# A change to a kernel

A Trainium2 kernel in raw Bass. Each change is traced through the code before it is run; then its result is given, and at the end why.

## The inputs

From the reference program:

~~~python
kernel_name = 'mk_early_fusion_d1_tok_img1024_r4_64d3b9'
~~~

The reference program's inputs, by name, type and shape:

~~~text
x: float32 [8, 512, 256, 4]
txt: float32 [8, 77, 256]
L0_tok_weight: float32 [256, 4]
L0_tok_weighted_sum: float32 [256, 256]
L0_attn_in_proj_weight: float32 [768, 256]
L0_attn_in_proj_bias: float32 [768]
L0_attn_logit_scale: float32 [16, 1, 1]
L0_attn_head_scale: float32 [16, 1, 1]
L0_attn_out_w: float32 [256, 256]
L0_attn_out_b: float32 [256]
L0_ffn_gamma1: float32 [256]
L0_ffn_Wq: float32 [256, 256]
L0_ffn_bq: float32 [256]
L0_ffn_Wdown: float32 [256, 64]
L0_ffn_bdown: float32 [64]
L0_ffn_Wup: float32 [64, 512]
L0_ffn_bup: float32 [512]
L0_ffn_Wo: float32 [256, 256]
L0_ffn_bo: float32 [256]
L0_ffn_gamma2: float32 [256]
L0_ffn_Wg: float32 [256, 8]
L0_ffn_bg: float32 [8]
L0_ffn_We: float32 [8, 256, 256]
~~~

## The kernel

This version passes the check below. Parts that the changes do not touch are left out, as marked.

~~~python
import concourse.bass as bass
from concourse import mybir
from contextlib import ExitStack
F32 = mybir.dt.float32
BF16 = mybir.dt.bfloat16
F16 = mybir.dt.float16
U32 = mybir.dt.uint32
I32 = mybir.dt.int32
ALU = mybir.AluOpType
ACT = mybir.ActivationFunctionType
AX = mybir.AxisListType
P = 128
B = 8
N_IMG, N_TXT = 512, 77
D = 256
KC = D // P
H, HD = 16, 16
FX = D * 4
XC = FX // P
IMG_TILES = N_IMG * B // P
TOKENS = (N_IMG + N_TXT) * B
TILES = -(-TOKENS // P)
TAIL = TOKENS - (TILES - 1) * P
LAT = 64
E = 8
BIG = float(2 ** 120)
RSQRT_MAGIC = 0x5F3759DF
LN_EPS, RMS_EPS = 1e-5, 1e-6
MEAN, RS, NM, RR = range(4)
NR = MEAN
XB = 6
XT = 3
MIX = 4
MIX0 = 3
HEAD = range(TILES - 2, TILES + 1)
AHEAD = 4
WS = 256.0
NBIAS = 3 * D + D + D + D + E
BC = -(-NBIAS // P)
def wait(eng, sem, value):
    if not isinstance(value, int) or value > 0:
        eng.wait_ge(sem, value)
def settle(eng, sem):
    eng.wait_ge(sem, 1)
def tiles_in_order(eng, body, back, ahead, unroll=2, last_ahead=None, start=None, then=None):
    first = -(-(back + 1) // unroll) * unroll
    turns = (TILES - (last_ahead or ahead) - first) // unroll
    for i in range(-ahead if start is None else start, first):
        body(i, i % unroll)
    with eng.Fori(first // unroll, first // unroll + turns) as g:
        for p in range(unroll):
            body(g * unroll + p, p)
    for i in range(first + unroll * turns, TILES + back):
        body(i, i % unroll)
        if then:
            then(i)
def in_tail(head, i):
    if i in HEAD:
        turn = i - HEAD[-1] - 1
        head(turn, turn % 2)
def real(i, k):
    return not isinstance(i, int) or 0 <= i + k < TILES
def build(nc, x, txt, wst_in, w_rep, in_w, logit, head, out_w, g1, wq, wd, bd, wu, bu, bv, bo, bq, bg,
          wo, g2, wg, we, biases, bscale_c, ident_c, amask_c, fmask_c, out):
    with ExitStack() as ctx, ExitStack() as phase1:
        def sb(name, shape, dt=F32, stack=ctx):
            return stack.enter_context(nc.sbuf_tensor(name, shape, dt))
        def halves(name, shape):
            return sb(name + "_h", shape, F16), sb(name + "_l", shape, F16)
        def sem(name):
            return ctx.enter_context(nc.semaphore(name))
        h_all = sb("h_all", [P, TILES, D])
        cf_all = sb("cf_all", [P, TILES, 4])
        ident = sb("ident", [P, P])
        inw_h, inw_l = halves("inw", [P, KC, 3 * D])
        outw_h, outw_l = halves("outw", [P, KC, D])
# ... lines 77 to 80 left out
        wo_h, wo_l = halves("wo", [P, KC, D])
# ... lines 82 to 96 left out
        neghalf = sb("neghalf", [P, TILES])
        onehalf = sb("onehalf", [P, 2 * H])
        ln_eps = sb("ln_eps", [P, 1])
        rms_eps = sb("rms_eps", [P, 1])
# ... lines 101 to 120 left out
        def sb1(name, shape, dt=F32):
            return sb(name, shape, dt, phase1)
        def halves1(name, shape):
            return sb1(name + "_h", shape, F16), sb1(name + "_l", shape, F16)
# ... lines 125 to 154 left out
        bank = [ctx.enter_context(nc.psum_tensor(f"bank{n}", [P, 512], F32)) for n in range(8)]
        def product(dst, a_h, a_l, b_h, b_l, chunks, start=True, stop=True):
            for c in range(chunks):
                nc.tensor.matmul(dst, a_h(c), b_h(c), start=start and c == 0, stop=False)
                nc.tensor.matmul(dst, a_h(c), b_l(c), start=False, stop=False)
                last = nc.tensor.matmul(dst, a_l(c), b_h(c), start=False, stop=stop and c == chunks - 1)
            return last
        def rows_times(dst, t_h, t_l, w_h, w_l, bias=None):
            last = product(dst, lambda c: t_h[:, c, :], lambda c: t_l[:, c, :], w_h, w_l, KC, stop=bias is None)
            if bias is not None:
                last = nc.tensor.matmul(dst, ones3[:, :], brow[:, bias], start=False, stop=True)
            return last
# ... lines 167 to 206 left out
        WU_AT, TXT_AT, BIAS_AT, LS_AT, BVEC_AT, ENTRY = 19, 5, 13, 20, 22, 25
# ... lines 208 to 212 left out
         a_shift, a_guess, a_qk, a_qkt, a_s, a_max, a_sub, a_exp, a_prt, a_av, a_rsum,
         a_on, a_onps, a_onh, a_onl, a_out, a_h, half_ready, a_st, a_mv, a_keep, p_newton, p_rn, p_kpad, p_bias,
         bvec_ps, bvec_ready) = map(sem, names)
        b_xt, b_qk, b_v, b_s, b_o, b_ot, b_out = bank[0], (bank[1], bank[7]), *bank[2:7]
        def attn_pe(pe):
            def sums(i, p, half):
                if not real(i, -1):
                    return
                if half == 0:
                    settle(pe, c_in)
                    pe.wait_ge(a_prt, i)
                    pe.wait_ge(a_v, i)
                for h in range(half * 8, half * 8 + 8):
                    for j in range(4):
                        q = slice(32 * j, 32 * j + 32)
                        last = nc.tensor.matmul(b_o[q, h * 17:h * 17 + 17], pr_t[1 - p][q, h, :],
                                                vaug[1 - p][q, h, :], start=True, stop=True)
                if half == 1:
                    last.then_inc(a_av, 1)
            def scores(pairs):
                for pair in pairs:
                    for j in range(4):
                        q = slice(32 * j, 32 * j + 32)
                        last = nc.tensor.matmul(b_s[q, pair * 64:pair * 64 + 64], q_t[q, pair, :], k_t[q, pair, :],
                                                start=False, stop=True, skip_group_check=True)
                return last
            def body(i, p):
                if real(i, 0):
                    pe.wait_ge(a_qkt, i + 1)
                    wait(pe, a_sub, i)
                    nc.tensor.matmul(b_s[:, :], am[:, 0:P], am[:, P:], start=True, stop=True,
                                     skip_group_check=True)
                    scores(range(0, 4))
                if real(i, 0):
                    scores(range(4, 8)).then_inc(a_s, 1)
                if real(i, -2):
                    pe.wait_ge(a_onl, i - 1)
                    wait(pe, a_h, i - 2)
                    if isinstance(i, int) and i == 2:
                        pe.wait_ge(bvec_ready, 1)
                    rows_times(b_out[:, 0:D], on_h, on_l, lambda c: outw_h[:, c, :], lambda c: outw_l[:, c, :]).then_inc(a_out, 1)
                if real(i, 1):
                    pe.wait_ge(a_xtl, i + 2)
                    wait(pe, a_v, i + 1)
                    rows_times(b_v[:, 0:D], *xt[1 - p], lambda c: inw_h[:, c, 2 * D:3 * D],
                               lambda c: inw_l[:, c, 2 * D:3 * D]).then_inc(a_vm, 1)
                if real(i, 3):
                    pe.wait_ge(a_xn, i + 4)
                    wait(pe, a_xtl, i + 3)
                    for c in range(KC):
                        last = nc.tensor.transpose(b_xt[:, c * P:(c + 1) * P], xn[:, c * P:(c + 1) * P], ident[:, :])
                    last.then_inc(a_xnps, 1)
                sums(i, p, 0)
                sums(i, p, 1)
                if real(i, 2):
                    pe.wait_ge(a_xtl, i + 3)
                    wait(pe, a_qk, i + 1)
                    rows_times(b_qk[p][:, :], *xt[p], lambda c: inw_h[:, c, 0:2 * D],
                               lambda c: inw_l[:, c, 0:2 * D], slice(0, 2 * D)).then_inc(a_qkm, 1)
                if real(i, -1):
                    pe.wait_ge(a_on, i)
                    for c in range(KC):
                        last = nc.tensor.transpose(b_ot[:, c * P:(c + 1) * P],
                                                   on[:, :, :].rearrange("p h d -> p (h d)")[:, c * P:(c + 1) * P],
                                                   ident[:, :])
                    last.then_inc(a_onps, 1)
            return body
        def attn_act(act):
            def body(i, p, part=None):
                if real(i, 3) and part != 1:
                    settle(act, tokw_ready)
                    wait(act, a_xnps, i + 3)
                    at = bass.ds(i + 3, 1)
                    nc.scalar.activation(xn[:, :], h_all[:, at, :].squeeze(1), ACT.Identity,
                                         bias=cf_all[:, at, NM:NM + 1].squeeze(1),
                                         scale=cf_all[:, at, RS:RS + 1].squeeze(1)).then_inc(a_xn, 1)
                if part == 0:
                    return
                if real(i, 0):
                    act.wait_ge(a_sub, i + 1)
                    wait(act, a_prt, i)
                    nc.scalar.activation(pr[:, :, :], sc[:, :, :], ACT.Exp).then_inc(a_exp, 1)
                if real(i, -2):
                    settle(act, tokw_ready)
                    act.wait_ge(a_mv, i - 1)
                    nc.scalar.activation(cf_all[:, bass.ds(i - 2, 1), 0:2].squeeze(1), mv[:, :], ACT.Copy).then_inc(a_keep, 1)
                if real(i, 2):
                    act.wait_ge(a_qkm, i + 3)
                    wait(act, a_ss, i + 2)
                    nc.scalar.activation(sq[:, :, :], b_qk[p][:, :], ACT.Square, scale=1.0 / WS).then_inc(a_sq, 1)
                    wait(act, p_kpad, i + 1)
                    nc.scalar.activation(kr[p][:, :], b_qk[p][:, D:2 * D], ACT.Copy, scale=1.0 / WS).then_inc(a_qkr, 1)
                if real(i, 3):
                    act.wait_ge(a_xnps, i + 4)
                    wait(act, a_vm, i + 2)
                    nc.scalar.activation(xt[1 - p][0][:, :, :], b_xt[:, 0:D], ACT.Copy).then_inc(a_xth, 1)
                if real(i, -1):
                    act.wait_ge(a_onps, i)
                    wait(act, a_out, i - 1)
                    nc.scalar.activation(on_h[:, :, :], b_ot[:, 0:D], ACT.Copy).then_inc(a_onh, 1)
                if real(i, 1):
                    act.wait_ge(a_vm, i + 2)
                    wait(act, a_av, i)
                    nc.scalar.activation(vaug[1 - p][:, :, 0:HD], b_v[:, 0:D], ACT.Copy, scale=1.0 / WS).then_inc(a_v, 1)
            return body
        def attn_dve(dve):
            s3 = b_s[:, :].rearrange("p (h m) -> p h m", h=H)
            o3 = b_o[:, 0:H * 17].rearrange("p (h d) -> p h d", d=17)
            def body(i, p):
                if real(i, 0):
                    dve.wait_ge(a_s, i + 1)
                    nc.vector.tensor_reduce(smax[:, :], s3, AX.X, ALU.max).then_inc(a_max, 1)
                if real(i, -2):
                    settle(dve, tokw_ready)
                    dve.wait_ge(a_out, i - 1)
                    dve.wait_ge(p_bias, i - 1)
                    hi = h_all[:, bass.ds(i - 2, 1), :].squeeze(1)
                    nc.vector.scalar_tensor_tensor(out=hi, in0=b_out[:, 0:D], scalar=1.0 / WS, in1=hi,
                                                   op0=ALU.mult, op1=ALU.add).then_inc(a_h, 1)
                if real(i, 0):
                    dve.wait_ge(a_max, i + 1)
# ... lines 334 to 366 left out
                if real(i, 2):
# ... lines 368 to 375 left out
                    dve.wait_ge(a_shift, i + 3)
                    nc.vector.tensor_scalar(rn[:, :].bitcast(I32), shifted[:, :].bitcast(I32), -1.0,
                                            float(RSQRT_MAGIC - (1 << 22)), ALU.mult, ALU.add).then_inc(a_guess, 1)
                if real(i, -1):
                    dve.wait_ge(a_onh, i)
                    wait(dve, a_out, i - 1)
                    nc.vector.tensor_tensor(on_l[:, :, :], b_ot[:, 0:D], on_h[:, :, :], ALU.subtract).then_inc(a_onl, 1)
                if real(i, 3):
                    dve.wait_ge(a_xth, i + 4)
                    nc.vector.tensor_tensor(xt[1 - p][1][:, :, :], b_xt[:, 0:D], xt[1 - p][0][:, :, :],
                                            ALU.subtract).then_inc(a_xtl, 1)
            return body
        def attn_pool(pool):
            def body(i, p):
                if real(i, 2):
                    n = 11 * (i + 2)
                    for k in range(3):
                        for m, (o, a, b, op) in enumerate(((rt, rn, rn, ALU.mult), (rt, rt, half_ss, ALU.mult),
                                                           (rt, onehalf, rt, ALU.subtract), (rn, rn, rt, ALU.mult))):
                            if k == 0 and m == 0:
                                pool.wait_ge(a_guess, i + 3)
                            else:
                                pool.wait_ge(p_newton, n + 4 * k + m)
                            step = nc.gpsimd.tensor_tensor(o[:, :], a[:, :], b[:, :], op)
                            step.then_inc(p_newton if (k, m) != (2, 3) else p_rn, 1)
                    raw = kr[p]
                    settle(pool, consts_ready)
                    pool.wait_ge(a_qkr, i + 3)
                    pool.wait_ge(p_rn, i + 3)
                    wait(pool, a_qkt, i + 2)
                    nc.gpsimd.tensor_tensor(kpad[:, :, 0:4:3, :], raw[:, :].rearrange("p (a s d) -> p a s d", s=2, d=HD),
                                            rn[:, H:].rearrange("p (a s) -> p a s", s=2).unsqueeze(3).to_broadcast([P, 8, 2, HD]),
                                            ALU.mult).then_inc(p_kpad, 1)
                if real(i, 1):
                    if isinstance(i, int) and i == -1:
                        pool.wait_ge(bvec_ready, 1)
                    settle(pool, consts_ready)
                    pool.wait_ge(a_xn, i + 2)
                    hi = h_all[:, bass.ds(i + 1, 1), :].squeeze(1)
                    nc.gpsimd.tensor_tensor(hi, hi, bvec[:, :], ALU.add).then_inc(p_bias, 1)
            return body
# ... lines 417 to 542 left out
                nc.gpsimd.tensor_scalar(gain["head"][:, :], headw[:, :], WS, None, ALU.mult).then_inc(gains_ready, 1)
# ... lines 544 to 645 left out
            def _(pe):
                def mix(i):
                    pe.wait_ge(lo_ready, i + 1)
                    if i >= MIX:
                        pe.wait_ge(h_ready, i - MIX + 1)
                    t_h, t_l = x_t[i % XT]
                    for c in range(XC):
                        if i == 0 and c % 2 == 0:
                            pe.wait_ge(tokw_ready, c // 2 + 1)
                        last = product(bank[MIX0 + i % MIX][:, 0:D], lambda _: t_h[:, c, :], lambda _: t_l[:, c, :],
                                       lambda _: tokw_h[:, c, :], lambda _: tokw_l[:, c, :], 1,
                                       start=c == 0, stop=c == XC - 1)
                    last.then_inc(mix_done, 1)
                attn = attn_pe(pe)
                for i in range(IMG_TILES):
                    mix(i)
                    if i == BVEC_AT:
                        pe.wait_ge(bv_ready, 2)
                        pe.wait_ge(brow_in, 16 * 3)
                        pe.wait_ge(w_lo, attn_pieces)
                        rows_times(bank[7][:, 0:D], bv_h, bv_l, lambda c: outw_h[:, c, :], lambda c: outw_l[:, c, :],
                                   slice(3 * D, 4 * D)).then_inc(bvec_ps, 1)
                    if i == ENTRY:
                        pe.wait_ge(c_in, 16 * 3)
                        attn(-3, 1)
                    if i == ENTRY + 3:
                        attn(-2, 0)
# ... lines 673 to 678 left out
        pr = sb("pr", [P, 16, 32])
        pr_t = [sb(f"pr_t{p}", [P, 16, 32]) for p in range(2)]
        rsum = sb("rsum", [P, H])
        on = sb("on", [P, H, HD])
        on_h, on_l = halves("on_t", [P, KC, P])
        mv3 = sb("mv3", [P, 2])
        cf = sb("cf", [P, 4])
        vtmp = sb("vtmp", [P, 1])
        ms = sb("ms", [P, 1])
        mse = sb("mse", [P, 1])
        ms2 = sb("ms2", [P, 1])
        x1 = sb("x1", [P, D])
# ... lines 691 to 695 left out
        of = sb("of", [P, H, 32])
# ... lines 697 to 710 left out
        res = sb("res", [P, D])
        p_mv, p_var, p_rs, p_ms, p_mse, p_rms, p_rr, p_all = (
            sem(n) for n in ("p_mv", "p_var", "p_rs", "p_ms", "p_mse", "p_rms", "p_rr", "p_all"))
        def ffn_coefficients(pool, j):
            at = bass.ds(j, 1)
            nc.gpsimd.tensor_copy(mv3[:, :], cf_all[:, at, 0:2].squeeze(1)).then_inc(p_mv, 1)
            pool.wait_ge(p_mv, j + 1)
            nc.gpsimd.tensor_tensor(vtmp[:, :], mv3[:, 1:2], ln_eps[:, :], ALU.add).then_inc(p_var, 1)
            wait(pool, p_all, j)
            pool.wait_ge(p_var, j + 1)
            nc.gpsimd.tensor_tensor(cf[:, RS:RS + 1], vtmp[:, :], neghalf[:, 0:1], ALU.pow).then_inc(p_rs, 1)
            settle(pool, consts_ready)
            pool.wait_ge(p_rs, j + 1)
            nc.gpsimd.tensor_scalar(ms[:, :], mv3[:, 1:2], cf[:, RS:RS + 1], cf[:, RS:RS + 1], ALU.mult, ALU.mult)
            nc.gpsimd.tensor_scalar(cf[:, NM:NM + 1], mv3[:, 0:1], cf[:, RS:RS + 1], -1.0, ALU.mult,
                                    ALU.mult).then_inc(p_ms, 1)
            pool.wait_ge(p_ms, j + 1)
            nc.gpsimd.tensor_tensor(mse[:, :], ms[:, :], rms_eps[:, :], ALU.add).then_inc(p_mse, 1)
            pool.wait_ge(p_mse, j + 1)
            nc.gpsimd.tensor_tensor(ms2[:, :], mse[:, :], neghalf[:, 0:1], ALU.pow).then_inc(p_rms, 1)
            pool.wait_ge(p_rms, j + 1)
            nc.gpsimd.tensor_tensor(cf[:, NR:NR + 1], ms2[:, :], cf[:, NM:NM + 1], ALU.mult)
            nc.gpsimd.tensor_tensor(cf[:, RR:RR + 1], ms2[:, :], cf[:, RS:RS + 1], ALU.mult).then_inc(p_rr, 1)
            settle(pool, consts_ready)
            pool.wait_ge(p_rr, j + 1)
            nc.gpsimd.tensor_copy(cf_all[:, at, :], cf[:, :].unsqueeze(1)).then_inc(p_all, 1)
# ... lines 737 to 741 left out
         f_s, f_max, f_sub, f_exp, f_prt, f_av, f_of, f_rsum, f_on, f_onps, f_onh, f_onl,
         f_wo, f_x2, f_ss2, f_logit, f_h2ps, f_h2h, f_h2l, f_gate, f_gmax, f_gexp, f_grec,
         f_gmul, f_we, f_comb, f_acc, f_x1, p_x1, p_hx2, p_t2, p_r2, p_latl, out_done) = map(sem, names)
        b_turn, b_q, b_kv, b_we, b_s3, b_o3, b_hn = bank[0], bank[1], bank[2], bank[3:5], bank[5], bank[6], bank[7]
        b_down, b_gate, b_wo = b_turn[:, D:D + P], b_q[:, D:D + E], b_hn[:, 0:D]
        EP = 2
        STEPS = E // EP
        def ffn_pe(pe):
            def experts(i, p, s):
                if real(i, -2):
                    wait(pe, f_comb, (i - 2) * STEPS + s - 1)
                    rows_times(b_we[s % 2][:, :], *h2_t[p], lambda c: we_h[:, c, s * EP:(s + 1) * EP, :],
                               lambda c: we_l[:, c, s * EP:(s + 1) * EP, :]).then_inc(f_we, 1)
            def scores(pairs):
                for pair in pairs:
                    for j in range(4):
                        q = slice(32 * j, 32 * j + 32)
                        last = nc.tensor.matmul(b_s3[q, pair * 32:pair * 32 + 32],
                                                fq_t[q, 2 * pair:2 * pair + 2, :].rearrange("r t h -> r (t h)"),
                                                kv_t[q, :, 2 * pair:2 * pair + 2],
                                                start=False, stop=True, skip_group_check=True)
                return last
            def sums(pairs, p):
                for pair in pairs:
                    for j in range(4):
                        q = slice(32 * j, 32 * j + 32)
                        last = nc.tensor.matmul(b_o3[q, pair * 32:pair * 32 + 32], v48[p][q, pair, 16:48],
                                                pr_t[0][q, pair, :], start=True, stop=True)
                return last
            def body(i, p):
                if real(i, 0):
                    pe.wait_ge(f_qt, i + 1)
                    nc.tensor.matmul(b_s3[:, :], fm[:, 0:P], fm[:, P:], start=True, stop=True,
                                     skip_group_check=True)
                    scores(range(0, 8))
                if real(i, -1):
                    pe.wait_ge(f_on, i)
                    wait(pe, f_h2l, i - 1)
                    if real(i, 0):
                        pe.wait_ge(f_lat, i + 1)
                    for c in range(KC):
                        last = nc.tensor.transpose(b_turn[:, c * P:(c + 1) * P],
                                                   on[:, :, :].rearrange("p h d -> p (h d)")[:, c * P:(c + 1) * P],
                                                   ident[:, :])
                    last.then_inc(f_onps, 1)
                if real(i, 1):
                    pe.wait_ge(f_htl, i + 2)
# ... lines 789 to 792 left out
                    scores(range(8, 16)).then_inc(f_s, 1)
                experts(i, p, 0)
                if real(i, 1):
                    wait(pe, f_onl, i)
                    product(b_down, lambda c: wd_h[:, c, :], lambda c: wd_l[:, c, :], lambda c: hn_h[:, c, :],
                            lambda c: hn_l[:, c, :], KC).then_inc(f_down, 1)
                experts(i, p, 1)
                if real(i, -1):
                    pe.wait_ge(f_onl, i)
                    rows_times(b_wo, on_h, on_l, lambda c: wo_h[:, c, :], lambda c: wo_l[:, c, :]).then_inc(f_wo, 1)
                if real(i, 1):
                    pe.wait_ge(p_latl, i + 2)
                    wait(pe, f_kvt, i + 1)
                    nc.tensor.matmul(b_kv[:, :], lat_h[:, :], wu_c[:, :], start=True, stop=False)
                    nc.tensor.matmul(b_kv[:, :], lat_l[:, :], wu_b[:, :], start=False, stop=True).then_inc(f_kv, 1)
                if real(i, 0):
                    settle(pe, c_in)
                    pe.wait_ge(f_prt, i + 1)
                    wait(pe, f_of, i)
                    sums(range(0, 8), p)
                experts(i, p, 2)
                if real(i, 0):
                    sums(range(8, 16), p).then_inc(f_av, 1)
# ... lines 816 to 831 left out
                    rows_times(b_gate, *h2_t[1 - p], lambda c: wg_h[:, c, :], lambda c: wg_l[:, c, :]).then_inc(f_gate, 1)
            return body
        def ffn_act(act):
            def body(i, p):
                if real(i, -1):
                    act.wait_ge(f_onps, i)
                    wait(act, f_wo, i - 1)
                    nc.scalar.activation(on_h[:, :, :], b_turn[:, 0:D], ACT.Copy).then_inc(f_onh, 1)
                if real(i, 1):
                    act.wait_ge(f_q, i + 2)
                    wait(act, f_qpad, i + 1)
# ... lines 843 to 847 left out
                if real(i, 1):
# ... lines 849 to 851 left out
                    nc.scalar.activation(lat_h[:, :], b_down, ACT.Identity, bias=bd_s[:, :], scale=1.0 / WS)
                    nc.scalar.activation(lat[:, :], b_down[0:LAT, :], ACT.Identity, bias=bd_s[0:LAT, :],
                                         scale=1.0 / WS).then_inc(f_lat, 1)
                if real(i, -1):
                    act.wait_ge(f_x2, i)
                    wait(act, p_t2, i - 1)
                    nc.scalar.activation(junk[:, :], x2[:, :], ACT.Square, scale=WS * D ** -0.5,
# ... lines 859 to 890 left out
        def ffn_dve(dve):
            def combine(i, p, s):
                if not real(i, -2):
                    return
                dve.wait_ge(f_we, (i - 2) * STEPS + s + 1)
                if s == 0:
                    dve.wait_ge(f_gmul, i - 1)
                    dve.wait_ge(p_hx2, i - 1)
                else:
                    dve.wait_ge(f_comb, (i - 2) * STEPS + s)
                for k in range(EP):
                    e = s * EP + k
                    if k:
                        dve.wait_ge(f_acc, (i - 2) * STEPS + s + 1)
                    if e == E - 1:
                        wait(dve, out_done, (i - 2) * 16)
                    op = nc.vector.scalar_tensor_tensor(
                        out=(res if e == E - 1 else acc)[:, :], in0=b_we[s % 2][:, k * D:(k + 1) * D],
                        scalar=gate[p][:, e:e + 1], in1=(acc if e else hx2[p])[:, :], op0=ALU.mult, op1=ALU.add)
                    op.then_inc(f_comb if k else f_acc, 1)
            def body(i, p):
                if real(i, -1):
                    dve.wait_ge(f_onh, i)
                    nc.vector.tensor_tensor(on_l[:, :, :], b_turn[:, 0:D], on_h[:, :, :], ALU.subtract).then_inc(f_onl, 1)
                if real(i, 0):
                    dve.wait_ge(f_s, i + 1)
                    s3 = b_s3[:, :].rearrange("p (h m) -> p h m", m=32)
# ... lines 918 to 923 left out
                if real(i, 0):
                    dve.wait_ge(f_exp, i + 1)
                    wait(dve, f_av, i)
                    nc.vector.transpose(pr_t[0][:, :, :], pr[:, :, :]).then_inc(f_prt, 1)
                combine(i, p, 1)
                if real(i, -1):
                    dve.wait_ge(f_wo, i)
# ... lines 931 to 942 left out
                if real(i, 1):
                    nc.vector.transpose(v48[1 - p][:, :, 0:32],
                                        kv_t[:, :, :].rearrange("r g (p t) -> r p g t", t=2)).then_inc(f_qt, 1)
                combine(i, p, 2)
                if real(i, 0):
                    dve.wait_ge(f_av, i + 1)
                    nc.vector.transpose(of[:, :, :], b_o3[:, :].rearrange("r (t h) -> r h t", h=H)).then_inc(f_of, 1)
                    dve.wait_ge(f_of, i + 1)
                    nc.vector.reciprocal(rsum[:, :], of[:, :, HD:HD + 1]).then_inc(f_rsum, 1)
                if real(i, -1):
                    dve.wait_ge(f_h2h, i)
                    nc.vector.tensor_tensor(h2_t[1 - p][1][:, :, :], b_turn[:, 0:D], h2_t[1 - p][0][:, :, :],
                                            ALU.subtract).then_inc(f_h2l, 1)
                if real(i, 0):
                    dve.wait_ge(f_rsum, i + 1)
                    wait(dve, f_onps, i)
                    nc.vector.tensor_tensor(on[:, :, :], of[:, :, 0:HD], rsum[:, :].unsqueeze(2).to_broadcast([P, H, HD]),
                                            ALU.mult).then_inc(f_on, 1)
                if real(i, 2):
                    dve.wait_ge(f_hth, i + 3)
# ... lines 963 to 979 left out
        def ffn_pool(pool):
            def body(i, p):
                if real(i, 1):
                    pool.wait_ge(f_qraw, i + 2)
                    wait(pool, f_qt, i + 1)
                    nc.gpsimd.tensor_tensor(qpad[:, :, 0:HD], qraw[:, :].rearrange("p (h d) -> p h d", d=HD),
                                            bq_s[:, :].rearrange("p (h d) -> p h d", d=HD), ALU.add).then_inc(f_qpad, 1)
                if real(i, 1):
                    pool.wait_ge(f_lat, i + 2)
                    wait(pool, f_kv, i + 1)
                    nc.gpsimd.tensor_tensor(lat_l[0:LAT, :], lat[:, :], lat_h[0:LAT, :], ALU.subtract).then_inc(p_latl, 1)
                if real(i, -1):
                    pool.wait_ge(f_ss2, i)
                    nc.gpsimd.tensor_tensor(t2[:, :], ss2[:, :], rms_ws[:, :], ALU.add).then_inc(p_t2, 1)
                    pool.wait_ge(p_t2, i)
                    wait(pool, f_gmul, i - 2)
                    nc.gpsimd.tensor_tensor(r2[1 - p][:, :], t2[:, :], neghalf[:, 0:1], ALU.pow).then_inc(p_r2, 1)
                    settle(pool, consts_ready)
                    wait(pool, f_acc, (i - 3) * STEPS + 1)
                    nc.gpsimd.tensor_tensor(hx2[1 - p][:, :], h_all[:, bass.ds(i - 1, 1), :].squeeze(1), x2[:, :],
                                            ALU.add).then_inc(p_hx2, 1)
                if real(i, 0):
                    pool.wait_ge(f_x1, i + 1)
                    wait(pool, f_x2, i)
                    nc.gpsimd.tensor_tensor(x1b[:, :], x1[:, :], bo_s[:, :], ALU.add).then_inc(p_x1, 1)
                if real(i, AHEAD) and real(i, 0):
                    ffn_coefficients(pool, i + AHEAD)
            return body
        with nc.Block() as block:
            @block.tensor
            def _(pe):
                head = ffn_pe(pe)
                tiles_in_order(pe, attn_pe(pe), 2, 3, start=-1, then=lambda i: in_tail(head, i))
            @block.scalar
            def _(act):
                head = ffn_act(act)
                tiles_in_order(act, attn_act(act), 2, 3, start=-1, then=lambda i: in_tail(head, i))
            @block.vector
            def _(dve):
                head = ffn_dve(dve)
                tiles_in_order(dve, attn_dve(dve), 2, 3, start=-1, then=lambda i: in_tail(head, i))
            @block.gpsimd
            def _(pool):
                coefficients(pool, early, IMG_TILES)
                head = ffn_pool(pool)
                def then(i):
                    k = i + 1 - HEAD[0]
                    for j in range(2 * k, 2 * k + 2):
                        if 0 <= j < AHEAD:
                            pool.wait_ge(a_keep, j + 1)
                            ffn_coefficients(pool, j)
                    in_tail(head, i)
                tiles_in_order(pool, attn_pool(pool), 2, 3, start=-1, then=then)
        with nc.Block() as block:
            @block.tensor
            def _(pe):
                tiles_in_order(pe, ffn_pe(pe), 2, 3, start=0)
            @block.scalar
            def _(act):
                tiles_in_order(act, ffn_act(act), 2, 3, start=0)
            @block.vector
            def _(dve):
                tiles_in_order(dve, ffn_dve(dve), 2, 3, start=0)
            @block.gpsimd
            def _(pool):
                tiles_in_order(pool, ffn_pool(pool), 2, 3, last_ahead=AHEAD, start=0)
            @block.sync
            def _(sp):
                with sp.Fori(0, TILES - 1) as i:
                    sp.wait_ge(f_comb, (i + 1) * STEPS)
                    sp.dma_start(out[bass.ds(i * P, P), :], res[:, :]).then_inc(out_done, 16)
                sp.wait_ge(f_comb, TILES * STEPS)
                sp.dma_start(out[(TILES - 1) * P:TOKENS, :], res[0:TAIL, :]).then_inc(out_done, 16)
                sp.wait_ge(out_done, TILES * 16)
def kernel(**inputs):
# ... lines 1055 to 1058 left out
    def rows(t):
        return np.ascontiguousarray(np.swapaxes(t, 0, 1)).reshape(t.shape[0] * t.shape[1], -1)
    def columns(v):
        return v.reshape(KC, P).T
# ... lines 1063 to 1088 left out
    for name, v in arrays.items():
        put[f"in_{name}"] = np.ascontiguousarray(v)
        args[name] = nc.dram_tensor(f"in_{name}", v.shape, mybir.dt.from_np(v.dtype), kind="ExternalInput").ap()
    out = nc.dram_tensor("out", (TOKENS, D), F32, kind="ExternalOutput").ap()
# ... lines 1093 to 1097 left out
~~~

## The check

Each version is built for the chip and then run in the instruction-level simulator with its race detector on. The run must end, and the outputs must be finite and agree with the reference within bounds. A version can fail by a data race, a semaphore race, a deadlock, NaN or inf, wrong values, a read of memory that it has not written, or a refusal by the build. The simulator fills memory that was never written with NaN and refuses most reads of bytes that still belong to an earlier tile.

## Change 1, to the kernel above

~~~diff
--- before.py
+++ after.py
@@ -32,7 +32,7 @@
 XT = 3
 MIX = 4
 MIX0 = 3
-HEAD = range(TILES - 2, TILES + 1)
+HEAD = range(TILES - 4, TILES + 2)
 AHEAD = 4
 WS = 256.0
 NBIAS = 3 * D + D + D + D + E
@@ -42,7 +42,7 @@
         eng.wait_ge(sem, value)
 def settle(eng, sem):
     eng.wait_ge(sem, 1)
-def tiles_in_order(eng, body, back, ahead, unroll=2, last_ahead=None, start=None, then=None):
+def tiles_in_order(eng, body, back, ahead, unroll=2, last_ahead=None, start=None, tail=None):
     first = -(-(back + 1) // unroll) * unroll
     turns = (TILES - (last_ahead or ahead) - first) // unroll
     for i in range(-ahead if start is None else start, first):
@@ -51,13 +51,20 @@
         for p in range(unroll):
             body(g * unroll + p, p)
     for i in range(first + unroll * turns, TILES + back):
-        body(i, i % unroll)
-        if then:
-            then(i)
-def in_tail(head, i):
-    if i in HEAD:
-        turn = i - HEAD[-1] - 1
+        if tail:
+            tail(i)
+        else:
+            body(i, i % unroll)
+def in_tail(body, head, i):
+    p, turn = i % 2, i - HEAD[0] - 3
+    if i not in HEAD:
+        body(i, p)
+    elif turn < 0:
+        body(i, p)
         head(turn, turn % 2)
+    else:
+        body(i, p, 2)
+        head(turn, turn % 2, lambda: body(i, p, 3))
 def real(i, k):
     return not isinstance(i, int) or 0 <= i + k < TILES
 def build(nc, x, txt, wst_in, w_rep, in_w, logit, head, out_w, g1, wq, wd, bd, wu, bu, bv, bo, bq, bg,
@@ -213,7 +220,8 @@
          a_shift, a_guess, a_qk, a_qkt, a_s, a_max, a_sub, a_exp, a_prt, a_av, a_rsum,
          a_on, a_onps, a_onh, a_onl, a_out, a_h, half_ready, a_st, a_mv, a_keep, p_newton, p_rn, p_kpad, p_bias,
          bvec_ps, bvec_ready) = map(sem, names)
-        b_xt, b_qk, b_v, b_s, b_o, b_ot, b_out = bank[0], (bank[1], bank[7]), *bank[2:7]
+        b_xt, b_qk, b_v, b_s, b_o, b_ot = bank[0], (bank[1], bank[7]), *bank[2:6]
+        b_out = b_ot[:, D:2 * D]
         def attn_pe(pe):
             def sums(i, p, half):
                 if not real(i, -1):
@@ -236,7 +244,18 @@
                         last = nc.tensor.matmul(b_s[q, pair * 64:pair * 64 + 64], q_t[q, pair, :], k_t[q, pair, :],
                                                 start=False, stop=True, skip_group_check=True)
                 return last
-            def body(i, p):
+            def turned(i):
+                if real(i, -1):
+                    pe.wait_ge(a_on, i)
+                    wait(pe, a_h, i - 1)
+                    for c in range(KC):
+                        last = nc.tensor.transpose(b_ot[:, c * P:(c + 1) * P],
+                                                   on[:, :, :].rearrange("p h d -> p (h d)")[:, c * P:(c + 1) * P],
+                                                   ident[:, :])
+                    last.then_inc(a_onps, 1)
+            def body(i, p, part=None):
+                if part == 3:
+                    return turned(i)
                 if real(i, 0):
                     pe.wait_ge(a_qkt, i + 1)
                     wait(pe, a_sub, i)
@@ -250,7 +269,7 @@
                     wait(pe, a_h, i - 2)
                     if isinstance(i, int) and i == 2:
                         pe.wait_ge(bvec_ready, 1)
-                    rows_times(b_out[:, 0:D], on_h, on_l, lambda c: outw_h[:, c, :], lambda c: outw_l[:, c, :]).then_inc(a_out, 1)
+                    rows_times(b_out, on_h, on_l, lambda c: outw_h[:, c, :], lambda c: outw_l[:, c, :]).then_inc(a_out, 1)
                 if real(i, 1):
                     pe.wait_ge(a_xtl, i + 2)
                     wait(pe, a_v, i + 1)
@@ -269,16 +288,18 @@
                     wait(pe, a_qk, i + 1)
                     rows_times(b_qk[p][:, :], *xt[p], lambda c: inw_h[:, c, 0:2 * D],
                                lambda c: inw_l[:, c, 0:2 * D], slice(0, 2 * D)).then_inc(a_qkm, 1)
-                if real(i, -1):
-                    pe.wait_ge(a_on, i)
-                    for c in range(KC):
-                        last = nc.tensor.transpose(b_ot[:, c * P:(c + 1) * P],
-                                                   on[:, :, :].rearrange("p h d -> p (h d)")[:, c * P:(c + 1) * P],
-                                                   ident[:, :])
-                    last.then_inc(a_onps, 1)
+                if part != 2:
+                    turned(i)
             return body
         def attn_act(act):
+            def turned(i):
+                if real(i, -1):
+                    act.wait_ge(a_onps, i)
+                    wait(act, a_out, i - 1)
+                    nc.scalar.activation(on_h[:, :, :], b_ot[:, 0:D], ACT.Copy).then_inc(a_onh, 1)
             def body(i, p, part=None):
+                if part == 3:
+                    return turned(i)
                 if real(i, 3) and part != 1:
                     settle(act, tokw_ready)
                     wait(act, a_xnps, i + 3)
@@ -306,10 +327,8 @@
                     act.wait_ge(a_xnps, i + 4)
                     wait(act, a_vm, i + 2)
                     nc.scalar.activation(xt[1 - p][0][:, :, :], b_xt[:, 0:D], ACT.Copy).then_inc(a_xth, 1)
-                if real(i, -1):
-                    act.wait_ge(a_onps, i)
-                    wait(act, a_out, i - 1)
-                    nc.scalar.activation(on_h[:, :, :], b_ot[:, 0:D], ACT.Copy).then_inc(a_onh, 1)
+                if part != 2:
+                    turned(i)
                 if real(i, 1):
                     act.wait_ge(a_vm, i + 2)
                     wait(act, a_av, i)
@@ -318,7 +337,14 @@
         def attn_dve(dve):
             s3 = b_s[:, :].rearrange("p (h m) -> p h m", h=H)
             o3 = b_o[:, 0:H * 17].rearrange("p (h d) -> p h d", d=17)
-            def body(i, p):
+            def turned(i):
+                if real(i, -1):
+                    dve.wait_ge(a_onh, i)
+                    wait(dve, a_out, i - 1)
+                    nc.vector.tensor_tensor(on_l[:, :, :], b_ot[:, 0:D], on_h[:, :, :], ALU.subtract).then_inc(a_onl, 1)
+            def body(i, p, part=None):
+                if part == 3:
+                    return turned(i)
                 if real(i, 0):
                     dve.wait_ge(a_s, i + 1)
                     nc.vector.tensor_reduce(smax[:, :], s3, AX.X, ALU.max).then_inc(a_max, 1)
@@ -327,7 +353,7 @@
                     dve.wait_ge(a_out, i - 1)
                     dve.wait_ge(p_bias, i - 1)
                     hi = h_all[:, bass.ds(i - 2, 1), :].squeeze(1)
-                    nc.vector.scalar_tensor_tensor(out=hi, in0=b_out[:, 0:D], scalar=1.0 / WS, in1=hi,
+                    nc.vector.scalar_tensor_tensor(out=hi, in0=b_out, scalar=1.0 / WS, in1=hi,
                                                    op0=ALU.mult, op1=ALU.add).then_inc(a_h, 1)
                 if real(i, 0):
                     dve.wait_ge(a_max, i + 1)
@@ -376,10 +402,8 @@
                     dve.wait_ge(a_shift, i + 3)
                     nc.vector.tensor_scalar(rn[:, :].bitcast(I32), shifted[:, :].bitcast(I32), -1.0,
                                             float(RSQRT_MAGIC - (1 << 22)), ALU.mult, ALU.add).then_inc(a_guess, 1)
-                if real(i, -1):
-                    dve.wait_ge(a_onh, i)
-                    wait(dve, a_out, i - 1)
-                    nc.vector.tensor_tensor(on_l[:, :, :], b_ot[:, 0:D], on_h[:, :, :], ALU.subtract).then_inc(a_onl, 1)
+                if part != 2:
+                    turned(i)
                 if real(i, 3):
                     dve.wait_ge(a_xth, i + 4)
                     nc.vector.tensor_tensor(xt[1 - p][1][:, :, :], b_xt[:, 0:D], xt[1 - p][0][:, :, :],
@@ -681,9 +705,13 @@
         rsum = sb("rsum", [P, H])
         on = sb("on", [P, H, HD])
         on_h, on_l = halves("on_t", [P, KC, P])
+        frsum = sb("frsum", [P, H])
+        fon = sb("fon", [P, H, HD])
+        fon_h, fon_l = halves("fon_t", [P, KC, P])
         mv3 = sb("mv3", [P, 2])
         cf = sb("cf", [P, 4])
         vtmp = sb("vtmp", [P, 1])
+        var4 = sb("var4", [P, AHEAD])
         ms = sb("ms", [P, 1])
         mse = sb("mse", [P, 1])
         ms2 = sb("ms2", [P, 1])
@@ -711,8 +739,36 @@
         res = sb("res", [P, D])
         p_mv, p_var, p_rs, p_ms, p_mse, p_rms, p_rr, p_all = (
             sem(n) for n in ("p_mv", "p_var", "p_rs", "p_ms", "p_mse", "p_rms", "p_rr", "p_all"))
+        def first_coefficients(pool, part):
+            wide = [P, AHEAD]
+            mean, rs, nm, rr = (cf_all[:, 0:AHEAD, k:k + 1].squeeze(2) for k in (MEAN, RS, NM, RR))
+            if part == 0:
+                pool.wait_ge(a_keep, AHEAD)
+                nc.gpsimd.tensor_copy(var4[:, :], rs).then_inc(p_mv, AHEAD)
+                pool.wait_ge(p_mv, AHEAD)
+                nc.gpsimd.tensor_tensor(rr, var4[:, :], ln_eps[:, :].to_broadcast(wide), ALU.add).then_inc(p_var, AHEAD)
+                pool.wait_ge(p_var, AHEAD)
+                nc.gpsimd.tensor_tensor(rs, rr, neghalf[:, 0:AHEAD], ALU.pow).then_inc(p_rs, AHEAD)
+            if part == 1:
+                pool.wait_ge(p_rs, AHEAD)
+                nc.gpsimd.tensor_tensor(rr, var4[:, :], rs, ALU.mult)
+                nc.gpsimd.tensor_scalar(nm, mean, -1.0, None, ALU.mult).then_inc(p_ms, AHEAD)
+                pool.wait_ge(p_ms, AHEAD)
+                nc.gpsimd.tensor_tensor(nm, nm, rs, ALU.mult)
+                nc.gpsimd.tensor_tensor(rr, rr, rs, ALU.mult).then_inc(p_mse, AHEAD)
+            if part == 2:
+                pool.wait_ge(p_mse, AHEAD)
+                nc.gpsimd.tensor_tensor(var4[:, :], rr, rms_eps[:, :].to_broadcast(wide), ALU.add).then_inc(p_rms, AHEAD)
+                pool.wait_ge(p_rms, AHEAD)
+                nc.gpsimd.tensor_tensor(rr, var4[:, :], neghalf[:, 0:AHEAD], ALU.pow).then_inc(p_rr, AHEAD)
+            if part == 3:
+                pool.wait_ge(p_rr, AHEAD)
+                nc.gpsimd.tensor_tensor(cf_all[:, 0:AHEAD, NR:NR + 1].squeeze(2), rr, nm, ALU.mult)
+                nc.gpsimd.tensor_tensor(rr, rr, rs, ALU.mult).then_inc(p_all, AHEAD)
         def ffn_coefficients(pool, j):
             at = bass.ds(j, 1)
+            if isinstance(j, int) and j == AHEAD:
+                pool.wait_ge(p_all, AHEAD)
             nc.gpsimd.tensor_copy(mv3[:, :], cf_all[:, at, 0:2].squeeze(1)).then_inc(p_mv, 1)
             pool.wait_ge(p_mv, j + 1)
             nc.gpsimd.tensor_tensor(vtmp[:, :], mv3[:, 1:2], ln_eps[:, :], ALU.add).then_inc(p_var, 1)
@@ -742,14 +798,16 @@
          f_s, f_max, f_sub, f_exp, f_prt, f_av, f_of, f_rsum, f_on, f_onps, f_onh, f_onl,
          f_wo, f_x2, f_ss2, f_logit, f_h2ps, f_h2h, f_h2l, f_gate, f_gmax, f_gexp, f_grec,
          f_gmul, f_we, f_comb, f_acc, f_x1, p_x1, p_hx2, p_t2, p_r2, p_latl, out_done) = map(sem, names)
-        b_turn, b_q, b_kv, b_we, b_s3, b_o3, b_hn = bank[0], bank[1], bank[2], bank[3:5], bank[5], bank[6], bank[7]
-        b_down, b_gate, b_wo = b_turn[:, D:D + P], b_q[:, D:D + E], b_hn[:, 0:D]
+        b_q, b_s3, b_o3, b_turn, b_we, b_hn, b_kv = bank[0], bank[1], bank[2], bank[3], bank[4:6], bank[6], bank[7]
+        b_down, b_gate, b_wo = b_kv[:, 0:P], b_q[:, D:D + E], b_hn[:, 0:D]
         EP = 2
         STEPS = E // EP
         def ffn_pe(pe):
             def experts(i, p, s):
                 if real(i, -2):
                     wait(pe, f_comb, (i - 2) * STEPS + s - 1)
+                    if isinstance(i, int) and i == 2 and s == 1:
+                        pe.wait_ge(a_h, TILES)
                     rows_times(b_we[s % 2][:, :], *h2_t[p], lambda c: we_h[:, c, s * EP:(s + 1) * EP, :],
                                lambda c: we_l[:, c, s * EP:(s + 1) * EP, :]).then_inc(f_we, 1)
             def scores(pairs):
@@ -766,9 +824,9 @@
                     for j in range(4):
                         q = slice(32 * j, 32 * j + 32)
                         last = nc.tensor.matmul(b_o3[q, pair * 32:pair * 32 + 32], v48[p][q, pair, 16:48],
-                                                pr_t[0][q, pair, :], start=True, stop=True)
+                                                pr_t[1][q, pair, :], start=True, stop=True)
                 return last
-            def body(i, p):
+            def body(i, p, middle=None):
                 if real(i, 0):
                     pe.wait_ge(f_qt, i + 1)
                     nc.tensor.matmul(b_s3[:, :], fm[:, 0:P], fm[:, P:], start=True, stop=True,
@@ -777,11 +835,11 @@
                 if real(i, -1):
                     pe.wait_ge(f_on, i)
                     wait(pe, f_h2l, i - 1)
-                    if real(i, 0):
-                        pe.wait_ge(f_lat, i + 1)
+                    if isinstance(i, int) and i == 1:
+                        pe.wait_ge(a_sub, TILES)
                     for c in range(KC):
                         last = nc.tensor.transpose(b_turn[:, c * P:(c + 1) * P],
-                                                   on[:, :, :].rearrange("p h d -> p (h d)")[:, c * P:(c + 1) * P],
+                                                   fon[:, :, :].rearrange("p h d -> p (h d)")[:, c * P:(c + 1) * P],
                                                    ident[:, :])
                     last.then_inc(f_onps, 1)
                 if real(i, 1):
@@ -793,13 +851,15 @@
                     scores(range(8, 16)).then_inc(f_s, 1)
                 experts(i, p, 0)
                 if real(i, 1):
-                    wait(pe, f_onl, i)
+                    wait(pe, f_kvt, i + 1)
                     product(b_down, lambda c: wd_h[:, c, :], lambda c: wd_l[:, c, :], lambda c: hn_h[:, c, :],
                             lambda c: hn_l[:, c, :], KC).then_inc(f_down, 1)
                 experts(i, p, 1)
                 if real(i, -1):
                     pe.wait_ge(f_onl, i)
-                    rows_times(b_wo, on_h, on_l, lambda c: wo_h[:, c, :], lambda c: wo_l[:, c, :]).then_inc(f_wo, 1)
+                    rows_times(b_wo, fon_h, fon_l, lambda c: wo_h[:, c, :], lambda c: wo_l[:, c, :]).then_inc(f_wo, 1)
+                if middle:
+                    middle()
                 if real(i, 1):
                     pe.wait_ge(p_latl, i + 2)
                     wait(pe, f_kvt, i + 1)
@@ -809,6 +869,8 @@
                     settle(pe, c_in)
                     pe.wait_ge(f_prt, i + 1)
                     wait(pe, f_of, i)
+                    if isinstance(i, int) and i == 0:
+                        pe.wait_ge(a_v, TILES)
                     sums(range(0, 8), p)
                 experts(i, p, 2)
                 if real(i, 0):
@@ -832,11 +894,11 @@
                     rows_times(b_gate, *h2_t[1 - p], lambda c: wg_h[:, c, :], lambda c: wg_l[:, c, :]).then_inc(f_gate, 1)
             return body
         def ffn_act(act):
-            def body(i, p):
+            def body(i, p, middle=None):
                 if real(i, -1):
                     act.wait_ge(f_onps, i)
                     wait(act, f_wo, i - 1)
-                    nc.scalar.activation(on_h[:, :, :], b_turn[:, 0:D], ACT.Copy).then_inc(f_onh, 1)
+                    nc.scalar.activation(fon_h[:, :, :], b_turn[:, 0:D], ACT.Copy).then_inc(f_onh, 1)
                 if real(i, 1):
                     act.wait_ge(f_q, i + 2)
                     wait(act, f_qpad, i + 1)
@@ -852,6 +914,8 @@
                     nc.scalar.activation(lat_h[:, :], b_down, ACT.Identity, bias=bd_s[:, :], scale=1.0 / WS)
                     nc.scalar.activation(lat[:, :], b_down[0:LAT, :], ACT.Identity, bias=bd_s[0:LAT, :],
                                          scale=1.0 / WS).then_inc(f_lat, 1)
+                if middle:
+                    middle()
                 if real(i, -1):
                     act.wait_ge(f_x2, i)
                     wait(act, p_t2, i - 1)
@@ -908,10 +972,10 @@
                         out=(res if e == E - 1 else acc)[:, :], in0=b_we[s % 2][:, k * D:(k + 1) * D],
                         scalar=gate[p][:, e:e + 1], in1=(acc if e else hx2[p])[:, :], op0=ALU.mult, op1=ALU.add)
                     op.then_inc(f_comb if k else f_acc, 1)
-            def body(i, p):
+            def body(i, p, middle=None):
                 if real(i, -1):
                     dve.wait_ge(f_onh, i)
-                    nc.vector.tensor_tensor(on_l[:, :, :], b_turn[:, 0:D], on_h[:, :, :], ALU.subtract).then_inc(f_onl, 1)
+                    nc.vector.tensor_tensor(fon_l[:, :, :], b_turn[:, 0:D], fon_h[:, :, :], ALU.subtract).then_inc(f_onl, 1)
                 if real(i, 0):
                     dve.wait_ge(f_s, i + 1)
                     s3 = b_s3[:, :].rearrange("p (h m) -> p h m", m=32)
@@ -924,7 +988,7 @@
                 if real(i, 0):
                     dve.wait_ge(f_exp, i + 1)
                     wait(dve, f_av, i)
-                    nc.vector.transpose(pr_t[0][:, :, :], pr[:, :, :]).then_inc(f_prt, 1)
+                    nc.vector.transpose(pr_t[1][:, :, :], pr[:, :, :]).then_inc(f_prt, 1)
                 combine(i, p, 1)
                 if real(i, -1):
                     dve.wait_ge(f_wo, i)
@@ -943,12 +1007,14 @@
                 if real(i, 1):
                     nc.vector.transpose(v48[1 - p][:, :, 0:32],
                                         kv_t[:, :, :].rearrange("r g (p t) -> r p g t", t=2)).then_inc(f_qt, 1)
+                if middle:
+                    middle()
                 combine(i, p, 2)
                 if real(i, 0):
                     dve.wait_ge(f_av, i + 1)
                     nc.vector.transpose(of[:, :, :], b_o3[:, :].rearrange("r (t h) -> r h t", h=H)).then_inc(f_of, 1)
                     dve.wait_ge(f_of, i + 1)
-                    nc.vector.reciprocal(rsum[:, :], of[:, :, HD:HD + 1]).then_inc(f_rsum, 1)
+                    nc.vector.reciprocal(frsum[:, :], of[:, :, HD:HD + 1]).then_inc(f_rsum, 1)
                 if real(i, -1):
                     dve.wait_ge(f_h2h, i)
                     nc.vector.tensor_tensor(h2_t[1 - p][1][:, :, :], b_turn[:, 0:D], h2_t[1 - p][0][:, :, :],
@@ -956,7 +1022,7 @@
                 if real(i, 0):
                     dve.wait_ge(f_rsum, i + 1)
                     wait(dve, f_onps, i)
-                    nc.vector.tensor_tensor(on[:, :, :], of[:, :, 0:HD], rsum[:, :].unsqueeze(2).to_broadcast([P, H, HD]),
+                    nc.vector.tensor_tensor(fon[:, :, :], of[:, :, 0:HD], frsum[:, :].unsqueeze(2).to_broadcast([P, H, HD]),
                                             ALU.mult).then_inc(f_on, 1)
                 if real(i, 2):
                     dve.wait_ge(f_hth, i + 3)
@@ -1008,41 +1074,32 @@
         with nc.Block() as block:
             @block.tensor
             def _(pe):
-                head = ffn_pe(pe)
-                tiles_in_order(pe, attn_pe(pe), 2, 3, start=-1, then=lambda i: in_tail(head, i))
+                body, head = attn_pe(pe), ffn_pe(pe)
+                tiles_in_order(pe, body, 2, 3, start=-1, tail=lambda i: in_tail(body, head, i))
+                tiles_in_order(pe, head, 2, 3, start=3)
             @block.scalar
             def _(act):
-                head = ffn_act(act)
-                tiles_in_order(act, attn_act(act), 2, 3, start=-1, then=lambda i: in_tail(head, i))
+                body, head = attn_act(act), ffn_act(act)
+                tiles_in_order(act, body, 2, 3, start=-1, tail=lambda i: in_tail(body, head, i))
+                tiles_in_order(act, head, 2, 3, start=3)
             @block.vector
             def _(dve):
-                head = ffn_dve(dve)
-                tiles_in_order(dve, attn_dve(dve), 2, 3, start=-1, then=lambda i: in_tail(head, i))
+                body, head = attn_dve(dve), ffn_dve(dve)
+                tiles_in_order(dve, body, 2, 3, start=-1, tail=lambda i: in_tail(body, head, i))
+                tiles_in_order(dve, head, 2, 3, start=3)
             @block.gpsimd
             def _(pool):
                 coefficients(pool, early, IMG_TILES)
-                head = ffn_pool(pool)
-                def then(i):
-                    k = i + 1 - HEAD[0]
-                    for j in range(2 * k, 2 * k + 2):
-                        if 0 <= j < AHEAD:
-                            pool.wait_ge(a_keep, j + 1)
-                            ffn_coefficients(pool, j)
-                    in_tail(head, i)
-                tiles_in_order(pool, attn_pool(pool), 2, 3, start=-1, then=then)
-        with nc.Block() as block:
-            @block.tensor
-            def _(pe):
-                tiles_in_order(pe, ffn_pe(pe), 2, 3, start=0)
-            @block.scalar
-            def _(act):
-                tiles_in_order(act, ffn_act(act), 2, 3, start=0)
-            @block.vector
-            def _(dve):
-                tiles_in_order(dve, ffn_dve(dve), 2, 3, start=0)
-            @block.gpsimd
-            def _(pool):
-                tiles_in_order(pool, ffn_pool(pool), 2, 3, last_ahead=AHEAD, start=0)
+                body, head = attn_pool(pool), ffn_pool(pool)
+                def tail(i):
+                    body(i, i % 2)
+                    if HEAD[0] - 4 <= i < HEAD[0]:
+                        first_coefficients(pool, i - HEAD[0] + 4)
+                    if i in HEAD:
+                        turn = i - HEAD[0] - 3
+                        head(turn, turn % 2)
+                tiles_in_order(pool, body, 2, 3, start=-1, last_ahead=8, tail=tail)
+                tiles_in_order(pool, head, 2, 3, last_ahead=AHEAD, start=3)
             @block.sync
             def _(sp):
                 with sp.Fori(0, TILES - 1) as i:
~~~

### Trace

1. Hunks in order.
- `HEAD` becomes `range(TILES - 4, TILES + 2)`; `tiles_in_order` gets `tail` in place of `then`; `in_tail` calls `body` itself, with parts 2 and 3 for late tiles.
- `b_out` moves from bank 6 to `b_ot[:, D:2 * D]`, in bank 5.
- The PE, ACT and DVE attention bodies split out `turned`; PE's copy adds a wait on `a_h`.
- New SBUF: `frsum`, `fon`, `fon_h`, `fon_l`, `var4`, about 3.1 KB per partition.
- `first_coefficients` works on four tiles at once, with increments of 4.
- FFN banks are renumbered: q 0, s3 1, o3 2, turn 3, we 4 and 5, hn 6, kv 7. `b_down` moves into `b_kv`.
- FFN uses `pr_t[1]`, `fon`, `frsum`; PE gains waits on `a_h`, `a_sub`, `a_v`; `middle` hooks are added.
- The two blocks merge into one; the FFN loops start at 3.

2. Loop bounds. TOKENS = 589*8 = 4712, TILES = 37, HEAD = 33..38. For attention on PE, ACT and DVE: first = 4, turns = (37-3-4)//2 = 15, so Fori covers 4..33 and the tail covers 34..38. Turn = i-36, so i=34..38 gives turns -2..2, and the FFN loop starts at 3. For Pool, `last_ahead=8` gives turns = 12, a tail from 28, coefficients at 29..32, and turns -3..2.
Question: turn -3 is never issued on PE, ACT and DVE, because i=33 runs in Fori. Does it contain work? That needs a `real(i, 3)` part in the FFN bodies. The printed FFN parts reach only `real(i, 2)` (`dve.wait_ge(f_hth, i + 3)`); Pool's turn -3 is empty, since `real(i, AHEAD) and real(i, 0)` is false. Parts of ffn_pe, ffn_act and ffn_dve are left out, so this stays an unseen risk. The old code did issue turn -3.

3. Bank 5 is shared by `b_ot` and `b_out`. Take i=10. PE writes `b_out` for tile 8 after `a_onl >= 9`, so ACT and DVE have finished reading tile 8's transpose. DVE reads `b_out` and raises `a_h` to 9. `turned(10)` waits `a_on >= 10` and `a_h >= 9` before writing `b_ot`. ACT then waits `a_onps >= 10`, and DVE waits `a_onh >= 10`. The Trainium skill says two engines may not touch one bank and quadrant at once; no overlap remains. The `first_mm` clear over the whole bank happens with no group open there.

4. Attention banks against FFN banks.
- Bank 0: the last `b_xt` (tile 36) is written at i=33; PE waits `a_xtl >= 37` at i=34, and `b_q` starts at turn -1, i=35.
- Bank 7: `b_qk[1]` last holds tile 35; PE at i=35 waits `a_qkt >= 36` before head(-1) writes `b_down`.
- Bank 1: tile 36; PE at i=36 waits `a_qkt >= 37` before `b_s3`. The DVE lines that raise `a_qkt` are left out, but the keys depend on the reads of `b_qk`.
- Bank 2: `pe.wait_ge(a_v, TILES)` precedes the first `sums`.
- Bank 3: `pe.wait_ge(a_sub, TILES)` at i == 1 precedes the first `b_turn` transpose.
- Bank 4: `turned(37)` waits `a_on >= 37`, after which nobody reads `b_o`; experts start at turn 2.
- Bank 5: `pe.wait_ge(a_h, TILES)` at s == 1.
- Bank 6: attention no longer uses it, and phase 1 lies in an earlier block.

5. `b_down` inside `b_kv`. For tile i+1, PE waits `f_kvt >= i + 1`, so tile i's kv is consumed. ACT reads `b_down` into `lat_h`, then `lat`, with `f_lat` on the second; Pool subtracts after `f_lat`; PE overwrites the bank only after `p_latl >= i + 2`. The removed `f_lat` wait protected only the old place of `b_down` in `b_turn`.

6. Shared SBUF.
- `pr`: attention tile 36 is exponentiated at i=36, and DVE transposes it into `pr_t[0]`. FFN's ACT exponent at turn 0 must follow it. That line is left out, but its input comes from DVE's `f_sub` in head(0), queued behind that transpose on a strict FIFO engine.
- `pr_t[1]` last held tile 35, summed at i=36. DVE formed tile 35's `on` in body(36), after the sums, before head(0) writes `pr_t[1]`.
- `on`, `on_h`, `on_l` and `rsum` have separate FFN copies, and each printed FFN writer and reader was renamed alike: `fon` by DVE then PE, `fon_h` by ACT then DVE and PE, `fon_l` by DVE then PE.

7. Deadlock through `middle`, at i=36 and turn 0. PE reaches `turned(36)` after scores, q and down, whose waits come from earlier turns. It then needs `a_on >= 36` and `a_h >= 35`, both issued in DVE's body(36, part 2), ahead of head(0). ACT's middle needs PE's transpose, and DVE's needs ACT's copy. DVE before its middle may wait for kv of tile 1, which PE issues after its own middle, but PE needs nothing from DVE's middle there. At turn 1 PE also waits `f_onl >= 1` before its middle; that comes from the starts of ACT's and DVE's head(1). At turn 2 `turned(38)` is empty. There is no cycle.
What followed `turned` in the old bodies is ACT's `real(i, 1)` and DVE's `real(i, 3)`; both are false for i >= 36, so the postponement reorders nothing else.

8. `first_coefficients`. rr = var+eps; rs = rr^-0.5; rr = var*rs; nm = -mean*rs; rr = var*rs*rs; var4 = rr+rms_eps; rr = var4^-0.5; NR = rr*nm; rr = rr*rs. These agree with `ffn_coefficients`. NR shares MEAN's slot and is written after `mean` was read. The in-place writes stay in each core's own partitions. Pool waits `p_mv`, `p_var`, `p_rs`, `p_ms`, `p_mse`, `p_rms` and `p_rr` between dependent steps. Consecutive unsemaphored pairs are covered by the second's increment, as they complete in order per core.
Counts: after 4, tile 4 raises each to 5, and `p_mv >= 5` matches j+1. ACT does not see `p_all` rise before all four are written. An increment of 4 by an engine is unusual: the Trainium skill lists compute semaphores as incremented by 1, while noting DMA's 16. Whether the builder accepts 4 is not visible.

9. Pool without the block barrier. For j=4 at i=36 no `a_keep >= 5` wait is printed, but Pool waited `a_qkr >= 37`, raised by ACT in body 34 behind `a_keep` of tile 32. For j=33 and later, `f_qraw` waits place Pool behind ACT's whole attention tail. `h_all` of tile 36 is final in DVE's body 38; its statistics reach ACT's `a_keep`, which precedes any use of it by FFN.
FFN Pool resumes at 3, then Fori 4..31 and a tail from 32: every j from 4 to 36 occurs once (0+4 at turn 0 up to 32+4).

10. Output. `sp` counts `f_comb` per tile, and DVE waits `out_done` before rewriting `res`. Merging the blocks does not alter this.

11. Weighing. No visible line fails. The riskiest new sharing is bank 5, closed by `wait(pe, a_h, i - 1)`. The remaining doubts are the unissued turn -3, which would hang the kernel if a hidden part uses `real(i, 3)`, and the increments of 4. The forecast is a pass, with a hang as the main alternative.

Verdict before the run: it passes the check (chance of passing: 68 in 100).

### Result

The version deadlocked.

~~~text
DeadlockException: Deadlock detected!
simulate(): machine quiescent with 14 timeline(s) still parked — deadlock:
  Core 0: ACT waits for PE, PE waits for ACT.
  The program has branches, so an instruction said to be still to come may never run.
  Core 0: ACT is stuck at I-4972 (Activation, kernel.py:940): f_hnps (Sem187) is 0 and must be >= 1. PE I-2538 (Matmult, kernel.py:887) would add 1, but comes 1 instruction after I-2537, where PE is stuck; 8 more instructions would add to it.
  Core 0: PE is stuck at I-2537 (Matmult, kernel.py:887): f_hn (Sem186) is 0 and must be >= 1. ACT I-4976 (Activation, kernel.py:946) would add 1, but comes 2 instructions after I-4972, where ACT is stuck; 7 more instructions would add to it.
  Core
~~~

## Trying a fix

Step 2's unissued turn -3 is the fault. ACT waits at turn -2 for `f_hnps` >= 1; PE needs `f_hn` >= 1, whose first increment ACT now reaches two instructions later, likely for tile 1. Peeling i=33 supplies tile 0; PE and DVE skip it likewise.

~~~diff
--- before.py
+++ after.py
@@ -1076,15 +1076,15 @@
             def _(pe):
                 body, head = attn_pe(pe), ffn_pe(pe)
-                tiles_in_order(pe, body, 2, 3, start=-1, tail=lambda i: in_tail(body, head, i))
+                tiles_in_order(pe, body, 2, 3, start=-1, last_ahead=5, tail=lambda i: in_tail(body, head, i))
                 tiles_in_order(pe, head, 2, 3, start=3)
             @block.scalar
             def _(act):
                 body, head = attn_act(act), ffn_act(act)
-                tiles_in_order(act, body, 2, 3, start=-1, tail=lambda i: in_tail(body, head, i))
+                tiles_in_order(act, body, 2, 3, start=-1, last_ahead=5, tail=lambda i: in_tail(body, head, i))
                 tiles_in_order(act, head, 2, 3, start=3)
             @block.vector
             def _(dve):
                 body, head = attn_dve(dve), ffn_dve(dve)
-                tiles_in_order(dve, body, 2, 3, start=-1, tail=lambda i: in_tail(body, head, i))
+                tiles_in_order(dve, body, 2, 3, start=-1, last_ahead=5, tail=lambda i: in_tail(body, head, i))
                 tiles_in_order(dve, head, 2, 3, start=3)
             @block.gpsimd
~~~

With `last_ahead=5` the loop makes (37-5-4)//2 = 14 turns over tiles 4 to 31, and the tail runs 32 to 38, so i=33 issues turn -3 on all three engines. Pool finishes `first_coefficients` at i=32 without needing that turn, so no new cycle appears. Every attention body is still issued once. The deadlock hid all later FFN work, so a race or wait in the renumbered banks or left-out lines is the main risk; a pass is likelier. Chance of passing: 72 in 100.

The patched version passed the check.

The run confirms that issuing turn -3 ends the deadlock; the patched version was not run on a chip. The patch cures the fault and takes back no part of the change. It gives up one hardware-loop turn on each of three engines, whose bodies 32 and 33 are now unrolled. The PE and DVE hunks were not tested alone. That turn -3 yields ACT's tile 0 count rests on left-out lines. A direct `head(-3, 1)` before the tail is another place.

## Why change 1 failed

The deciding rule comes from the code's arithmetic: every prologue turn that holds work must be issued, so where only the tail issues the turns, it must begin no later than the index that stands for the first of them. The passing kernel kept it, with `HEAD` 35..37 and `turn = i - HEAD[-1] - 1`, so turn -3 fell at i=35, inside a tail from 34. A chip would hang too, since neither in-order wait can be met.

The trace in hindsight. Step 2 found the gap: "turn -3 is never issued on PE, ACT and DVE, because i=33 runs in Fori." It then set the gap aside as "an unseen risk" because the printed FFN parts reach only `real(i, 2)`. It also recorded "The old code did issue turn -3", but did not weigh that printed intent. The passing kernel drove the FFN bodies with `ahead` 3, and its old `turn = i - HEAD[-1] - 1` began at -3. The new `HEAD` has six entries, whose turns begin at -3 as well. A pipeline whose first declared turn is dropped on three engines should have been the finding.

Step 7's "There is no cycle" concerns the deadlock through `middle`, at turns 0, 1 and 2, and the patched version bears it out. No step walked turn -2, the first turn emitted on PE, ACT and DVE. Step 11's "No visible line fails" was false: the printed loop bounds and `HEAD` already drop a turn. Its next doubt was right, that this hangs the kernel if a hidden part uses `real(i, 3)`; that part is in left-out lines, so its place there is inferred from the messages and the patched run.

Step 8's doubt about increments of 4 is answered for this check: the patched version keeps them, and the build and the simulator accept them. Step 1's "about 3.1 KB per partition" is miscounted: 64 + 1024 + 2*512 + 16 is 2128 bytes, about 2.1 KB, which has no bearing on the hang.

To carry over. When a change moves a pipeline's prologue into the unrolled tail of another loop, compute the first tail index on every engine and check that it is no later than the index of the earliest prologue turn that holds work there, or issue that turn elsewhere, ahead of the turns that need it.
